# A change to a kernel

A Trainium2 kernel in raw Bass. Each change is traced through the code before it is run; then its result is given, and at the end why.

## The inputs

From the reference program:

~~~python
kernel_name = 'mk_gnn_preln_d1_gnn_r8_7851a4'
~~~

The reference program's inputs, by name, type and shape:

~~~text
x: float32 [12500, 128]
src: int32 [200000]
dst: int32 [200000]
L0_gnn_Wl0: float32 [128, 256]
L0_gnn_bl0: float32 [256]
L0_gnn_Wr0: float32 [128, 256]
L0_gnn_g0: float32 [256]
L0_gnn_b0: float32 [256]
L0_gnn_Wl1: float32 [256, 256]
L0_gnn_bl1: float32 [256]
L0_gnn_Wr1: float32 [256, 256]
L0_gnn_g1: float32 [256]
L0_gnn_b1: float32 [256]
L0_gnn_Wl2: float32 [256, 128]
L0_gnn_bl2: float32 [128]
L0_gnn_Wr2: float32 [256, 128]
~~~

## The kernel

This version passes the check below. Parts that the changes do not touch are left out, as marked.

~~~python
import concourse.bass as bass
from concourse import mybir
from contextlib import ExitStack
P = 128
NODES = 12500
EDGES = 200000
IN_C, HID, OUT_C = 128, 256, 128
EPS = 1e-5
BLOCKS = -(-NODES // P)
PADDED = BLOCKS * P
LAST_ROWS = NODES - (BLOCKS - 1) * P
TILES = -(-EDGES // P)
WALK = TILES + BLOCKS - 1
KCH = -(-WALK // P)
STEPS = KCH * P
# ... lines 16 to 24 stand in the diff
TAB_ROWS = STEPS
PAD_EDGES = TAB_ROWS * P - EDGES
BUCKETS = BLOCKS + 1
NO_NODE = 1 << 20
CH = 2 * P
CHUNKS = PADDED // CH
DEPTH = 4
WIDE = 8
GROUPS = 3
OUT_PARTS = 7
LAST_COLS = NODES - (CHUNKS - 1) * CH
def gnn_kernel(nc, x, src, dst, Wl0, bl0, Wr0, g0, b0, Wl1, bl1, Wr1, g1, b1, Wl2, bl2, Wr2, out):
# ... lines 37 to 41 left out
    ds = bass.ds
    ctx = ExitStack()
    with ctx:
        def sb(name, shape, dt=f32):
            return ctx.enter_context(nc.sbuf_tensor(name, shape, dt))
        def sem(name):
            return ctx.enter_context(nc.semaphore(name))
        def dram(name, shape, dt=f32):
            return nc.dram_tensor(name, shape, dt, kind="Internal").ap()
# ... lines 51 to 56 stand in the diff
        big = sb("big", [P, 3, PADDED])
        ring = sb("ring", [P, PER_IT, HID])
        onehot = sb("onehot", [P, PER_IT, P])
        idx_all = sb("idx_all", [P, STEPS], i32)
        rel_all = sb("rel_all", [P, STEPS])
        node_row = sb("node_row", [1, STEPS], i32)
        idx_now = sb("idx_now", [P, 2, HALF], i32)
        w0 = sb("w0", [P, 2, HID])
        w1 = sb("w1", [P, 2, 2, HID])
        w2 = sb("w2", [P, 2, 2 * OUT_C])
        cols = sb("cols", [P, 6, 2])
        bl2_col = sb("bl2_col", [P, 1])
# ... lines 69 to 71 left out
        ones = sb("ones", [P, P])
# ... lines 73 to 76 left out
        degrees = sb("degrees", [P, BLOCKS])
        firsts = sb("firsts", [P, KCH], i32)
        firsts_f = sb("firsts_f", [P, KCH])
        ends = sb("ends", [P, BLOCKS - 1])
# ... lines 81 to 84 left out
        stats = sb("stats", [P, 2 * CHUNKS, 6])
        rstd = sb("rstd", [P, BLOCKS])
        bn_mv = sb("bn_mv", [P, 2, 2])
        bn_scale = sb("bn_scale", [P, 2])
        bn_shift = sb("bn_shift", [P, 2])
        bn_tmp = sb("bn_tmp", [P, 2])
        outside = sb("outside", [P, 1], i32)
# ... lines 92 to 97 stand in the diff
        rel_f = big[:, 2, 3 * STEPS:4 * STEPS]
        starts_below = big[:, 2, 4 * STEPS:4 * STEPS + KCH * (BLOCKS - 1)].rearrange("p (c b) -> p c b", c=KCH)
        below = big[:, 2, 6 * STEPS:6 * STEPS + KCH * (BLOCKS - 1)].rearrange("p (c b) -> p c b", c=KCH)
        inside = big[:, 2, 4 * STEPS:5 * STEPS]
        src_by_edge, dst_by_edge = (big[:, 0, k * STEPS:(k + 1) * STEPS].bitcast(i32) for k in range(2, 4))
        bucket_i = big[:, 0, 4 * STEPS:5 * STEPS].bitcast(i32)
        bucket = big[:, 0, 5 * STEPS:6 * STEPS]
        sort_area = big[:, 0, 6 * STEPS:6 * STEPS + 8 * P].rearrange("p (k n) -> p k n", n=P)
        in_bucket, counts, base, before, earlier, bucket_no = (sort_area[:, k, 0:BUCKETS] for k in range(6))
# ... lines 107 to 110 left out
        ln_area = ring[:, 0:2, :].rearrange("p a c -> p (a c)")
        mv = ln_area[:, 0:2 * BLOCKS].rearrange("p (b s) -> p b s", s=2)
        nbias = ln_area[:, 2 * BLOCKS:3 * BLOCKS]
        x_nat = big[:, 1, :].rearrange("p (b f) -> p b f", f=IN_C)
        ps = ctx.enter_context(nc.psum_tensor("ps", [P, 8, 512], f32))
# ... lines 116 to 142 left out
        s_edgeT = sem("s_edgeT")
        s_edges = sem("s_edges")
# ... lines 145 to 154 left out
        s_tables = sem("s_tables")
        s_zero = sem("s_zero")
        s_idx = sem("s_idx")
        s_half = sem("s_half")
        s_rows = [sem(f"s_rows{k}") for k in range(PER_IT // PART)]
        s_hot = sem("s_hot")
        s_sum = sem("s_sum")
        s_acc = sem("s_acc")
        s_late_idx = sem("s_late_idx")
# ... lines 164 to 176 left out
        s_z = sem("s_z")
        s_bnst = sem("s_bnst")
        s_bnvar = sem("s_bnvar")
        s_bnsd = sem("s_bnsd")
# ... lines 181 to 194 stand in the diff
        s_finT = sem("s_finT")
        s_res = sem("s_res")
        s_out = sem("s_out")
        def chunks_of(u, depth=DEPTH):
            return CHUNKS // depth + (1 if u < CHUNKS % depth else 0)
        def each_chunk(eng, body, depth=DEPTH, before=None):
            turns = CHUNKS // depth
            for g in range(GROUPS if before else 1):
                first, last = (g * turns // GROUPS, (g + 1) * turns // GROUPS) if before else (0, turns)
                if before:
                    before(g)
                if g == 0:
                    for u in range(depth):
                        body(u, u, 0)
                with eng.Fori(max(first, 1), last) as t:
                    for u in range(depth):
                        body(t * depth + u, u, t)
            body(CHUNKS - 1, 0, turns)
# ... lines 213 to 218 stand in the diff
        def last_chunk(n):
            return isinstance(n, int) and n == CHUNKS - 1
        def if_irregular(eng):
            eng.wait_ge(s_outside, 1)
            return eng.If(nc.values_load(outside[0:1, 0:1], engines=[eng.engine], min_val=0, max_val=STEPS * P) > 0)
        block = ctx.enter_context(nc.Block())
        @block.sync
        def _(sp):
# ... lines 227 to 235 left out
            for g in range(GROUPS):
                first, end = (2 * n for n in group(g))
                full = min(end, BLOCKS - 1)
                sp.dma_start(x_nat[:, first:full, :],
                             x[first * P:full * P, :].rearrange("(b p) f -> p b f", p=P)).then_inc(s_x[g], 16)
            sp.dma_start(x_nat[0:LAST_ROWS, BLOCKS - 1, :], x[(BLOCKS - 1) * P:NODES, :]).then_inc(s_x[GROUPS - 1], 16)
            with if_irregular(sp):
                flat = [tab.rearrange("t e -> (t e)") for tab in (src_tab, dst_tab)]
                full = PAD_EDGES // P
                left = PAD_EDGES - full * P
                for k, (tab, edges) in enumerate(zip(flat, (src, dst))):
                    sp.dma_start(tab[0:EDGES].rearrange("(a n) -> a n", a=16),
                                 edges.rearrange("(a n) -> a n", a=16)).then_inc(s_tabs, 16)
                    sp.dma_start(tab[EDGES:EDGES + full * P].rearrange("(a n) -> a n", n=P),
                                 pads[0:full, k, :]).then_inc(s_tabs, 16)
# ... lines 251 to 253 left out
                with nc.allow_non_contiguous_dma(reason="only for edges that come unsorted"):
                    for tab, to in ((src_tab, src_by_edge), (dst_tab, dst_by_edge)):
                        sp.dma_start(to, tab[0:TAB_ROWS, :].rearrange("t e -> e t")).then_inc(s_by_edge, 16)
# ... lines 257 to 265 left out
            def store_h0(n, u, t):
                sp.wait_ge(s_h0, (n + 1) * 2)
                sp.dma_start(tb0[:, ds(n * 2, 2), :],
                             h0_stage[:, u, :].rearrange("p (j f) -> p j f", j=2)).then_inc(s_h0_out[u], 16)
            each_chunk(sp, store_h0, WIDE)
            for u in range(WIDE):
                sp.wait_ge(s_h0_out[u], 16 * chunks_of(u, WIDE))
            sp.sem_inc(s_tables, 1)
            sp.wait_ge(s_summed, 1)
            sp.dma_start(degree_dram.rearrange("(a n) -> a n", a=1), big[0:1, 2, :]).then_inc(s_degree_out, 16)
            sp.wait_ge(s_degree_out, 16)
            sp.dma_start(degrees[:, :], degree_dram.rearrange("(p j) -> p j", j=BLOCKS)).then_inc(s_degree, 16)
            sp.wait_ge(s_inv, 1)
            sp.dma_start(inverse_dram.rearrange("(p j) -> p j", j=BLOCKS), degrees[:, :]).then_inc(s_inv_out, 16)
            sp.wait_ge(s_inv_out, 16)
            for g in range(GROUPS):
                first, end = (CH * n for n in group(g))
# ... lines 283 to 312 stand in the diff
                sp.wait_ge(s_res, end // 2)
                full = min(end, BLOCKS - 1)
                sp.dma_start(out[first * P:full * P, :].rearrange("(b p) f -> p b f", p=P),
                             x_nat[:, first:full, :]).then_inc(s_out, 16)
            sp.dma_start(out[body_rows:NODES, :], x_nat[0:LAST_ROWS, BLOCKS - 1, :]).then_inc(s_out, 16)
            sp.wait_ge(s_out, 16 * (OUT_PARTS + 1))
        @block.gpsimd
        def _(pool):
# ... lines 321 to 324 left out
            pool.memset(x_nat[:, BLOCKS - 1, :], 0.0).then_inc(s_pads, 1)
# ... lines 326 to 328 left out
            pool.iota(block_end[:, :], [[P, BLOCKS - 1]], base=P, channel_multiplier=0, **f).then_inc(s_const, 1)
            pool.iota(block_no[:, :], [[1, BLOCKS - 1]], base=0, channel_multiplier=0, **f).then_inc(s_const, 1)
            pool.iota(step_no[:, :], [[P, KCH]], base=0, channel_multiplier=1, **f).then_inc(s_const, 1)
            pool.memset(ones[:, :], 1.0).then_inc(s_const, 1)
            with if_irregular(pool):
                with pool.Fori(0, TAB_ROWS) as t:
                    pool.wait_ge(s_place, t + 1)
                    pool.sem_inc(s_begin, 1)
                    for k, tab in enumerate((src_tab, dst_tab)):
# ... lines 338 to 342 left out
                pool.sem_inc(s_order, 1)
# ... lines 344 to 349 left out
                        ).then_inc(s_nat, 16)
            pool.wait_ge(s_edges, 2)
            pool.memset(big[:, 2, :], 0.0).then_inc(s_zero, 1)
# ... lines 353 to 369 stand in the diff
                            out=ring[:, 0, 0:width], out_offset=None, in_=table[layer][:, :],
                            in_offset=bass.IndirectOffsetOnAxis(ap=idx_now[:, 0, 0:1].bitcast(u32), axis=0),
                        ).then_inc(s_late_rows, 16)
        @block.scalar
        def _(act):
            for k, w in enumerate((Wl0, Wr0)):
                act.dma_start(w0[:, k, :], w).then_inc(s_weights, 16)
            for k, w in enumerate((Wl1, Wr1)):
                act.dma_start(w1[:, k], w.rearrange("(k p) n -> p k n", p=P)).then_inc(s_weights, 16)
            for k, w in enumerate((Wl2, Wr2)):
                act.dma_start(w2[:, :, k * OUT_C:(k + 1) * OUT_C],
                              w.rearrange("(k p) n -> p k n", p=P)).then_inc(s_weights, 16)
            with nc.allow_non_contiguous_dma(reason="vectors over the features"):
                for k, v in enumerate((bl0, g0, b0, bl1, g1, b1)):
                    act.dma_start(cols[:, k, :], v.rearrange("(m p) -> p m", p=P)).then_inc(s_weights, 16)
                act.dma_start(bl2_col[:, :], bl2.rearrange("(p a) -> p a", a=1)).then_inc(s_weights, 16)
            def group_sd(g):
                first, end = (2 * n for n in group(g))
                act.wait_ge(s_var, g + 1)
                nc.scalar.activation(rstd[:, first:end], rstd[:, first:end], ACT.Sqrt).then_inc(s_sd, 1)
                act.wait_ge(s_lncoef, g + 1)
            def normalise(n, u, t):
                wait(act, s_h0T, n - (WIDE - 1))
                wait(act, s_h0_out[u], t * 16)
                blocks, biases, scales = (a[:, ds(n * 2, 2)] for a in (x_nat, nbias, rstd))
                for j in range(2):
                    nc.scalar.activation(h0_stage[:, u, j * P:(j + 1) * P], blocks[:, j, :], ACT.Relu,
                                         bias=biases[:, j:j + 1], scale=scales[:, j:j + 1]).then_inc(s_h0, 1)
# ... lines 398 to 407 stand in the diff
            def evacuate_z(n, u, t):
                act.wait_ge(s_zmm, n + 1)
                z = big[:, 0:2, ds(n * CH, CH)]
                for m in range(2):
                    nc.scalar.activation(z[:, m, :], ps[:, u, m * CH:(m + 1) * CH], ACT.Identity,
                                         bias=cols[:, 0, m:m + 1]).then_inc(s_z, 1)
            each_chunk(act, evacuate_z, WIDE)
# ... lines 415 to 418 left out
            def relu_chunk(n, u, staged):
                z = big[:, 0:2, ds(n * CH, CH)]
                for m in range(2):
# ... lines 422 to 435 stand in the diff
            act.wait_ge(s_pmm, CHUNKS)
            stage_indices(2)
            act.wait_ge(s_summed, 3)
            def stage_result(n, u, t):
                wait(act, s_finT, n - (DEPTH - 1))
                nc.scalar.activation(h_stage[:, u, 0, :], big[:, 0, ds(n * CH, CH)], ACT.Copy).then_inc(s_fin, 1)
            each_chunk(act, stage_result)
        @block.tensor
        def _(pe):
            pe.sem_inc(s_sum, 2)
            pe.wait_ge(s_const, 6)
            pe.wait_ge(s_insides, 1)
            nc.tensor.matmul(ps[:, 0, 0:1], ones[:, :], inside_sum, start=True, stop=True).then_inc(s_total, 1)
            with if_irregular(pe):
                with pe.Fori(0, TAB_ROWS) as t:
                    pe.wait_ge(s_onehot, t + 1)
                    nc.tensor.matmul(ps[:, 0, 0:BUCKETS], ones[:, :], in_bucket, start=True, stop=True).then_inc(s_tally, 1)
                with pe.Fori(TAB_ROWS, 2 * TAB_ROWS) as t:
                    pe.wait_ge(s_onehot, t + 1)
                    nc.tensor.matmul(ps[:, 0, 0:BUCKETS], ones[:, :], in_bucket, start=True, stop=True)
                    nc.tensor.matmul(ps[:, 1, 0:BUCKETS], is_before, in_bucket, start=True, stop=True).then_inc(s_tally, 1)
                pe.wait_ge(s_cmp, KCH)
                for c in range(KCH):
                    last = nc.tensor.matmul(ps[:, 0, 0:BLOCKS - 1], ones[:, :], starts_below[:, c, :],
                                            start=(c == 0), stop=(c == KCH - 1))
                last.then_inc(s_counts, 1)
            pe.wait_ge(s_natf, 1)
            pe.wait_ge(s_outside, 1)
            for k, nat in enumerate((src_f, rel_f)):
                for c in range(KCH):
                    last = nc.tensor.transpose(ps[:, 4 * k + c // 4, (c % 4) * P:(c % 4 + 1) * P],
                                               nat[:, c * P:(c + 1) * P], ident[:, :])
                last.then_inc(s_edgeT, 1)
            def transpose_h0(n, u, t):
                pe.wait_ge(s_h0, (n + 1) * 2)
                wait(pe, s_h0ev, n - (WIDE - 1))
                for j in range(2):
                    last = nc.tensor.transpose(ps[:, u, j * P:(j + 1) * P], h0_stage[:, u, j * P:(j + 1) * P],
                                               ident[:, :])
                last.then_inc(s_h0T, 1)
            pe.wait_ge(s_edges, 2)
# ... lines 477 to 490 stand in the diff
                                                        start=True, stop=True)
                                continue
# ... lines 493 to 501 stand in the diff
                        second = ones[:, :] if layer == 0 else ring[:, 0, P:2 * P]
                        nc.tensor.matmul(ps[:, 0, P:2 * P], second, onehot[:, 0, :], start=True,
                                         stop=True).then_inc(s_late_sum, 1)
            sum_edges(0)
            pe.wait_ge(s_weights, 16 * 13)
            def z_mean_part(n, u):
                pe.wait_ge(s_mean, n + 1)
                for m in range(2):
                    last = nc.tensor.matmul(ps[:, u, m * CH:(m + 1) * CH], w0[:, 0, m * P:(m + 1) * P],
                                            big[:, 1, ds(n * CH, CH)], start=False, stop=True, skip_group_check=True)
                last.then_inc(s_zmm, 1)
            def z_chunk(n, u, t):
                wait(pe, s_z, (n - (WIDE - 1)) * 2)
                for m in range(2):
                    nc.tensor.matmul(ps[:, u, m * CH:(m + 1) * CH], w0[:, 1, m * P:(m + 1) * P],
                                     big[:, 0, ds(n * CH, CH)], start=(m == 0), stop=False, skip_group_check=True)
                if not isinstance(n, int) or n >= Z_LAG:
                    z_mean_part(n - Z_LAG, (u - Z_LAG) % WIDE)
            Z_LAG = 6
            pe.wait_ge(s_summed, 1)
            each_chunk(pe, z_chunk, WIDE)
# ... lines 523 to 529 stand in the diff
                    for k in range(2):
# ... lines 531 to 559 stand in the diff
                wait(pe, s_res, n - (DEPTH - 1))
                for j in range(2):
                    last = nc.tensor.transpose(ps[:, u, j * P:(j + 1) * P], h_stage[:, u, 0, j * P:(j + 1) * P],
                                               ident[:, :])
                last.then_inc(s_finT, 1)
            each_chunk(pe, transpose_result)
        @block.vector
        def _(dve):
            V = nc.vector
            done = {s_dve: 0, s_sort: 0}
            def link(ins, s=s_dve):
                done[s] += 1
# ... lines 572 to 577 stand in the diff
            dst_tiles = dst_nat.rearrange("p (c e) -> p c e", e=P)
            link(V.tensor_scalar(first_node[:, :], dst_tiles[:, :, 0], float(PADDED - P), None, ALU.min))
            def places_in_windows(last_one):
                for c in range(KCH):
# ... lines 582 to 586 left out
            link(V.scalar_tensor_tensor(out=inside, in0=rel_f, scalar=float(P), in1=inside, op0=ALU.is_lt, op1=ALU.mult))
            V.reduce_sum(inside_sum, inside, mybir.AxisListType.X).then_inc(s_insides, 1)
            dve.wait_ge(s_total, 1)
            V.tensor_scalar(outside[:, :], ps[:, 0, 0:1], -1.0, float(EDGES), ALU.mult, ALU.add).then_inc(s_outside, 1)
            with if_irregular(dve):
# ... lines 592 to 598 left out
                with dve.Fori(0, TAB_ROWS) as t:
                    V.tensor_scalar(in_bucket, bucket_no, bucket[:, ds(t, 1)], None, ALU.is_equal).then_inc(s_onehot, 1)
                    dve.wait_ge(s_tally, t + 1)
                    V.tensor_tensor(counts, counts, ps[:, 0, 0:BUCKETS], ALU.add).then_inc(s_tallied, 1)
# ... lines 603 to 605 left out
                with dve.Fori(TAB_ROWS, 2 * TAB_ROWS) as t:
# ... lines 607 to 609 left out
                    V.tensor_tensor(before, base, ps[:, 1, 0:BUCKETS], ALU.add).then_inc(s_tallied, 1)
                    dve.wait_ge(s_tallied, t * 4 - (4 * TAB_ROWS - TAB_ROWS - 1))
                    V.tensor_tensor(base, base, ps[:, 0, 0:BUCKETS], ALU.add)
                    V.tensor_tensor(earlier, before, in_bucket, ALU.mult).then_inc(s_tallied, 1)
# ... lines 614 to 620 left out
                    dve.sem_inc(s_place, 1)
# ... lines 622 to 628 left out
                link(V.tensor_scalar(ends[:, :], ps[:, 0, 0:BLOCKS - 1], 1.0, None, ALU.max), s_sort)
                link(V.tensor_tensor(ends[:, :], ends[:, :], block_no[:, :], ALU.add), s_sort)
                for c in range(KCH):
                    left = V.tensor_scalar(below[:, c, :], ends[:, :], step_no[:, c:c + 1], 0.0, ALU.is_le, ALU.add,
# ... lines 633 to 635 left out
                link(V.tensor_scalar(first_node[:, :], block_of[:, :], float(P), None, ALU.mult), s_sort)
                link(V.tensor_tensor(tile_no[:, :], step_no[:, :], block_of[:, :], ALU.subtract), s_sort)
                dve.sem_inc(s_ids, 1)
                dve.wait_ge(s_nat, 16 * 2 * KCH)
                places_in_windows(lambda ins: link(ins, s_sort))
            link(V.tensor_copy(first_node_i[:, :], first_node[:, :]))
# ... lines 642 to 651 stand in the diff
                def block_stats(into, blocks, count):
                    for j in range(count):
                        V.bn_stats(into[:, j, :], blocks[:, j, :]).then_inc(s_lnst, 1)
                with dve.Fori(first // DEPTH, end // DEPTH) as q:
                    block_stats(stats[:, ds(q * (2 * DEPTH), 2 * DEPTH), :], x_nat[:, ds(q * (2 * DEPTH), 2 * DEPTH), :],
                                2 * DEPTH)
                left = 2 * (end % DEPTH)
                block_stats(stats[:, 2 * end - left:2 * end, :], x_nat[:, 2 * end - left:2 * end, :], left)
                first, end = 2 * first, 2 * end
                dve.wait_ge(s_lnst, end)
                mean_g, half_diff, rstd_g, stats_g = mv[:, first:end, 0], mv[:, first:end, 1], rstd[:, first:end], stats[:, first:end]
                link(V.tensor_tensor(mean_g, stats_g[:, :, 1], stats_g[:, :, 4], ALU.add))
                link(V.tensor_scalar(mean_g, mean_g, 0.5, None, ALU.mult))
                link(V.tensor_tensor(half_diff, mean_g, stats_g[:, :, 4], ALU.subtract))
                link(V.tensor_tensor(half_diff, half_diff, half_diff, ALU.mult))
                link(V.tensor_tensor(rstd_g, stats_g[:, :, 2], stats_g[:, :, 5], ALU.add))
                link(V.scalar_tensor_tensor(out=rstd_g, in0=rstd_g, scalar=1.0 / IN_C, in1=half_diff,
                                            op0=ALU.mult, op1=ALU.add))
                V.tensor_scalar(rstd_g, rstd_g, EPS, None, ALU.add).then_inc(s_var, 1)
                dve.wait_ge(s_sd, g + 1)
                link(V.reciprocal(rstd_g, rstd_g))
                V.scalar_tensor_tensor(out=nbias[:, first:end], in0=mean_g, scalar=-1.0, in1=rstd_g,
                                       op0=ALU.mult, op1=ALU.mult).then_inc(s_lncoef, 1)
            def keep_h0T(n, u, t):
# ... lines 676 to 681 stand in the diff
                dve.wait_ge(s_h0, 2 * end)
                V.memset(big[:, 1, first * CH:end * CH], 0.0).then_inc(s_zero, 1)
            dve.wait_ge(s_node_row, 16)
# ... lines 685 to 705 stand in the diff
                    V.tensor_tensor(sums, sums, step[:, 0:P], ALU.add).then_inc(s_acc, 1)
                else:
                    first = 1 if layer == 0 else 0
                    sums = big[:, first:first + 2, ds(node, P)]
                    V.tensor_tensor(sums, sums, step.rearrange("p (m c) -> p m c", m=2), ALU.add).then_inc(s_acc, 1)
            def nodes_of(first, count):
                _, values = nc.values_load_multi_w_load_instructions(
                    node_row[0:1, ds(first, count)], engines=[mybir.EngineType.DVE],
                    min_val=0, max_val=PADDED - P,
# ... lines 715 to 741 stand in the diff
                            V.scalar_tensor_tensor(out=onehot[:, 0, :], in0=iota_row[:, :], scalar=rel,
                                                   in1=big[:, 2, ds(node, P)], op0=ALU.is_equal,
                                                   op1=ALU.mult).then_inc(s_late_hot, 1)
                        dve.wait_ge(s_late_sum, count)
                        sections, step = (slice(0, 1), ps[:, 0, 0:P]) if layer == 2 else \
                            (slice(1, 3) if layer == 0 else slice(0, 2), ps[:, 0, 0:2 * P])
                        sums = big[:, sections, ds(node, P)]
                        V.tensor_tensor(sums, sums, step.rearrange("p (m c) -> p m c", c=P), ALU.add).then_inc(s_late_acc, 1)
                        dve.wait_ge(s_late_acc, count)
                dve.sem_inc(s_summed, 1)
# ... lines 752 to 755 left out
            def chunk_stats(n):
                c = LAST_COLS if last_chunk(n) else CH
# ... lines 758 to 761 left out
            def mean_and_stats(n, u, t):
                both = big[:, 1:3, ds(n * CH, CH)]
                V.tensor_tensor(both[:, 0, :], both[:, 0, :], both[:, 1, :], ALU.mult).then_inc(s_mean, 1)
# ... lines 765 to 767 left out
            each_chunk(dve, mean_and_stats, WIDE, before=lambda g: dve.wait_ge(s_inv_all[g], 16))
            for n in range(CHUNKS - LAG, CHUNKS):
                dve.wait_ge(s_z, (n + 1) * 2)
                chunk_stats(n)
            def batch_norm(layer):
                dve.wait_ge(s_bnst, 2 * CHUNKS * (layer + 1))
# ... lines 774 to 776 left out
                V.tensor_scalar(bn_tmp[:, :], bn_mv[:, :, 1], EPS, None, ALU.add).then_inc(s_bnvar, 1)
                dve.wait_ge(s_bnsd, layer + 1)
                link(V.reciprocal(bn_tmp[:, :], bn_tmp[:, :]))
                link(V.tensor_tensor(bn_scale[:, :], bn_tmp[:, :], cols[:, 3 * layer + 1, :], ALU.mult))
                link(V.tensor_tensor(bn_tmp[:, :], bn_mv[:, :, 0], bn_scale[:, :], ALU.mult))
# ... lines 782 to 798 stand in the diff
            def keep_rows_2(n, u, t):
# ... lines 800 to 811 stand in the diff
                V.tensor_tensor(here, here, ps[:, u, 0:CH], ALU.add).then_inc(s_res, 1)
            each_chunk(dve, add_result)
_INS = ["x", "src", "dst", "L0_gnn_Wl0", "L0_gnn_bl0", "L0_gnn_Wr0", "L0_gnn_g0", "L0_gnn_b0", "L0_gnn_Wl1",
# ... lines 815 to 830 left out
~~~

## The check

Each version is built for the chip and then run in the instruction-level simulator with its race detector on. The run must end, and the outputs must be finite and agree with the reference within bounds. A version can fail by a data race, a semaphore race, a deadlock, NaN or inf, wrong values, a read of memory that it has not written, or a refusal by the build. The simulator fills memory that was never written with NaN and refuses most reads of bytes that still belong to an earlier tile.

## Change 1, to the kernel above

~~~diff
--- before.py
+++ after.py
@@ -16,9 +16,13 @@
 HALF = 8
 PER_IT = 2 * HALF
 PART = HALF // 2
-ITERS = -(-TILES // PER_IT)
-MAIN = ITERS * PER_IT
-LATE = STEPS - MAIN
+IN_TURN = (PER_IT, PER_IT - 1, PER_IT)
+ITERS = [-(-TILES // n) for n in IN_TURN]
+BASE = [sum(ITERS[:layer]) for layer in range(4)]
+MAIN = [n * t for n, t in zip(IN_TURN, ITERS)]
+LATE = [STEPS - m for m in MAIN]
+LATE_BASE = [sum(LATE[:layer]) for layer in range(3)]
+assert min(LATE) >= 0 and min(ITERS) >= BLOCKS
 FULL_C = TILES // P
 FULL_TILES = EDGES // P - FULL_C * P
 LEFT = EDGES % P
@@ -51,6 +55,7 @@
         src_tab = dram("src_tab", [TAB_ROWS, P], i32)
         dst_tab = dram("dst_tab", [TAB_ROWS, P], i32)
         node_dram = dram("node_dram", [STEPS], i32)
+        input_dram = [None, dram("input1", [CHUNKS, P, 2 * CH]), dram("input2", [CHUNKS, P, 2 * CH])]
         degree_dram = dram("degree_dram", [PADDED])
         inverse_dram = dram("inverse_dram", [PADDED])
         table = [dram("table0", [PADDED, IN_C]), dram("table1", [PADDED, HID]), dram("table2", [PADDED, OUT_C])]
@@ -92,6 +97,7 @@
         row_stage = ring[:, 0:2 * DEPTH, :].rearrange("p (u j) c -> p u j c", u=DEPTH)
         h0_stage = ring[:, 2 * DEPTH:4 * DEPTH, :]
         h_stage = ring[:, 2 * DEPTH:4 * DEPTH, :].rearrange("p (u j) c -> p u j c", u=DEPTH)
+        own_slot = [None, ring[:, PER_IT - 1, :].rearrange("p (k c) -> p k c", k=2), ring[:, PER_IT - 2:PER_IT, P:2 * P]]
         src_nat = big[:, 2, 0:STEPS].bitcast(i32)
         dst_nat = big[:, 2, STEPS:2 * STEPS].bitcast(i32)
         src_f = big[:, 2, 2 * STEPS:3 * STEPS]
@@ -181,14 +187,16 @@
         s_bn = sem("s_bn")
         s_h = sem("s_h")
         s_rowmm = sem("s_rowmm")
-        s_selfmm = sem("s_selfmm")
         s_rowev = sem("s_rowev")
-        s_selfev = sem("s_selfev")
+        s_bias = sem("s_bias")
+        s_input_out = [None] + [[sem(f"s_input{layer}_out{u}") for u in range(DEPTH)] for layer in (1, 2)]
+        s_own = sem("s_own")
+        s_own_acc = sem("s_own_acc")
         s_row_out = [sem(f"s_row_out{u}") for u in range(DEPTH)]
         s_h2 = sem("s_h2")
         s_pmm = sem("s_pmm")
         s_pev = sem("s_pev")
-        s_self2 = sem("s_self2")
+        s_bias2 = sem("s_bias2")
         s_p_out = [sem(f"s_p_out{u}") for u in range(DEPTH)]
         s_x_again = sem("s_x_again")
         s_fin = sem("s_fin")
@@ -213,6 +221,10 @@
         def group(g):
             turns = CHUNKS // WIDE
             return g * turns // GROUPS * WIDE, CHUNKS if g == GROUPS - 1 else (g + 1) * turns // GROUPS * WIDE
+        def in_half(layer, h):
+            return min(HALF, IN_TURN[layer] - h * HALF)
+        def half_free(layer, h, i):
+            return i * 2 + (2 * BASE[layer] + h + 1)
         def wait(eng, s, value):
             if not isinstance(value, int) or value > 0:
                 eng.wait_ge(s, value)
@@ -283,30 +295,38 @@
                 sp.dma_start(big[:, 2, first:end],
                              inverse_dram[first:end].rearrange("(a n) -> a n", a=1).to_broadcast([P, end - first])
                              ).then_inc(s_inv_all[g], 16)
-            tb1 = table[1].rearrange("(b p) f -> p b f", p=P)
-            def store_1(n, u, t):
-                sp.wait_ge(s_rowev, n + 1)
-                sp.dma_start(tb1[:, ds(n * 2, 2), :], row_stage[:, u]).then_inc(s_row_out[u], 16)
-            each_chunk(sp, store_1)
-            for u in range(DEPTH):
-                sp.wait_ge(s_row_out[u], 16 * chunks_of(u))
-            sp.sem_inc(s_tables, 1)
-            tb2 = table[2].rearrange("(b p) f -> p b f", p=P)
-            def store_2(n, u, t):
-                sp.wait_ge(s_pev, n + 1)
-                sp.dma_start(tb2[:, ds(n * 2, 2), :],
-                             row_stage[:, u, 0, :].rearrange("p (j f) -> p j f", j=2)).then_inc(s_p_out[u], 16)
-            each_chunk(sp, store_2)
-            for u in range(DEPTH):
-                sp.wait_ge(s_p_out[u], 16 * chunks_of(u))
-            sp.sem_inc(s_tables, 1)
             body_rows = (BLOCKS - 1) * P
-            for part in range(OUT_PARTS):
-                sp.wait_ge(s_sum, 2 + 2 * (2 * ITERS + 2 * (part + 1)))
-                first, end = (b * BLOCKS // OUT_PARTS for b in (part, part + 1))
-                full = min(end, BLOCKS - 1)
-                sp.dma_start(x_nat[:, first:full, :],
-                             x[first * P:full * P, :].rearrange("(b p) f -> p b f", p=P)).then_inc(s_x_again, 16)
+            def stores(layer, width, staged, rows_staged, rows_out):
+                to = table[layer].rearrange("(b p) f -> p b f", p=P)
+                def store(n, u, t):
+                    sp.wait_ge(staged, (n + 1) * 2)
+                    sp.dma_start(input_dram[layer][ds(n, 1)].rearrange("a p c -> p (a c)"),
+                                 h_stage[:, u].rearrange("p j c -> p (j c)")).then_inc(s_input_out[layer][u], 16)
+                    sp.wait_ge(rows_staged, n + 1)
+                    rows = row_stage[:, u] if width == CH else row_stage[:, u, 0, :].rearrange("p (j f) -> p j f", j=2)
+                    sp.dma_start(to[:, ds(n * 2, 2), :], rows).then_inc(rows_out[u], 16)
+                each_chunk(sp, store)
+                for u in range(DEPTH):
+                    sp.wait_ge(rows_out[u], 16 * chunks_of(u))
+                    sp.wait_ge(s_input_out[layer][u], 16 * chunks_of(u))
+                sp.sem_inc(s_tables, 1)
+            def load_own(layer, n, j):
+                sp.wait_ge(s_sum, half_free(layer, 1, n * 2 + j))
+                chunk = input_dram[layer][ds(n, 1)].rearrange("a p (k c) -> p (a k) c", k=2)
+                sp.dma_start(own_slot[layer], chunk[:, :, j * P:(j + 1) * P]).then_inc(s_own, 16)
+            stores(1, HID, s_h, s_rowev, s_row_out)
+            with sp.Fori(0, CHUNKS) as n:
+                for j in range(2):
+                    load_own(1, n, j)
+            stores(2, OUT_C, s_h2, s_pev, s_p_out)
+            with sp.Fori(0, CHUNKS - 1) as n:
+                for j in range(2):
+                    load_own(2, n, j)
+                sp.dma_start(x_nat[:, ds(n * 2, 2), :],
+                             x[ds(n * CH, CH), :].rearrange("(b p) f -> p b f", p=P)).then_inc(s_x_again, 16)
+            for j in range(2):
+                load_own(2, CHUNKS - 1, j)
+            sp.dma_start(x_nat[:, BLOCKS - 2, :], x[body_rows - P:body_rows, :]).then_inc(s_x_again, 16)
             sp.dma_start(x_nat[0:LAST_ROWS, BLOCKS - 1, :], x[body_rows:NODES, :]).then_inc(s_x_again, 16)
             for part in range(OUT_PARTS):
                 first, end = (b * BLOCKS // OUT_PARTS for b in (part, part + 1))
@@ -353,17 +373,17 @@
             for layer in range(3):
                 width = table[layer].shape[1]
                 pool.wait_ge(s_tables, layer + 1)
-                with pool.Fori(0, ITERS) as i:
+                with pool.Fori(0, ITERS[layer]) as i:
                     for h in range(2):
-                        pool.wait_ge(s_idx, i * 2 + (2 * ITERS * layer + h + 1))
+                        pool.wait_ge(s_idx, i * 2 + (2 * BASE[layer] + h + 1))
                         pool.sem_inc(s_half, 1)
-                        for j in range(HALF):
+                        for j in range(in_half(layer, h)):
                             pool.indirect_dma_start(
                                 out=ring[:, h * HALF + j, 0:width], out_offset=None, in_=table[layer][:, :],
                                 in_offset=bass.IndirectOffsetOnAxis(ap=idx_now[:, h, j:j + 1].bitcast(u32), axis=0),
                             ).then_inc(s_rows[(h * HALF + j) // PART], 16)
                 with if_irregular(pool):
-                    with pool.Fori(LATE * layer, LATE * (layer + 1)) as t:
+                    with pool.Fori(LATE_BASE[layer], LATE_BASE[layer] + LATE[layer]) as t:
                         pool.wait_ge(s_late_idx, t + 1)
                         pool.sem_inc(s_late_begin, 1)
                         pool.indirect_dma_start(
@@ -398,10 +418,11 @@
             each_chunk(act, normalise, WIDE, before=group_sd)
             act.wait_ge(s_h0T, CHUNKS)
             def stage_indices(layer):
-                with act.Fori(0, ITERS) as i:
+                with act.Fori(0, ITERS[layer]) as i:
                     for h in range(2):
-                        act.wait_ge(s_sum, i * 2 + (2 * ITERS * layer + h + 1))
-                        nc.scalar.activation(idx_now[:, h, :], idx_all[:, ds(i * PER_IT + h * HALF, HALF)],
+                        act.wait_ge(s_sum, half_free(layer, h, i))
+                        n = in_half(layer, h)
+                        nc.scalar.activation(idx_now[:, h, 0:n], idx_all[:, ds(i * IN_TURN[layer] + h * HALF, n)],
                                              ACT.Copy).then_inc(s_idx, 1)
             act.wait_ge(s_weights, 16 * 13)
             stage_indices(0)
@@ -422,14 +443,16 @@
                     nc.scalar.activation(h_stage[:, u, m, :], z[:, m, :], ACT.Relu,
                                          bias=bn_shift[:, m:m + 1], scale=bn_scale[:, m:m + 1]).then_inc(staged, 1)
             def relu_1(n, u, t):
-                wait(act, s_selfmm, n - (DEPTH - 1))
+                wait(act, s_rowmm, n - (DEPTH - 1))
+                wait(act, s_input_out[1][u], t * 16)
                 relu_chunk(n, u, s_h)
             batch_norm_sd(0)
             each_chunk(act, relu_1)
-            act.wait_ge(s_selfmm, CHUNKS)
+            act.wait_ge(s_rowmm, CHUNKS)
             stage_indices(1)
             def relu_2(n, u, t):
                 wait(act, s_pmm, n - (DEPTH - 1))
+                wait(act, s_input_out[2][u], t * 16)
                 relu_chunk(n, u, s_h2)
             batch_norm_sd(1)
             each_chunk(act, relu_2)
@@ -477,14 +500,19 @@
             each_chunk(pe, transpose_h0, WIDE)
             pe.wait_ge(s_h0ev, CHUNKS)
             def sum_edges(layer):
-                with pe.Fori(0, ITERS) as i:
+                def landed(part, i):
+                    count = [min(PART, IN_TURN[k] - part * PART) for k in range(3)]
+                    return i * (16 * count[layer]) + 16 * (count[layer] + sum(ITERS[k] * count[k] for k in range(layer)))
+                def turn(i, own):
                     for h in range(2):
-                        pe.wait_ge(s_hot, i * 2 + (2 * ITERS * layer + h + 1))
-                        pe.wait_ge(s_acc, i * PER_IT + (PER_IT * ITERS * layer + HALF * (h + 1)))
-                        for j in range(HALF):
+                        pe.wait_ge(s_hot, i * 2 + (2 * BASE[layer] + h + 1))
+                        pe.wait_ge(s_acc, i * PER_IT + (PER_IT * BASE[layer] + HALF * (h + 1)))
+                        if layer == 2 and h == 1:
+                            pe.wait_ge(s_own_acc, i + 1)
+                        for j in range(in_half(layer, h)):
                             k = h * HALF + j
                             if k % PART == 0:
-                                pe.wait_ge(s_rows[k // PART], i * (16 * PART) + 16 * PART * (ITERS * layer + 1))
+                                pe.wait_ge(s_rows[k // PART], landed(k // PART, i))
                             step = ps[:, k // 2, (k % 2) * 256:(k % 2) * 256 + 256]
                             if layer == 2:
                                 last = nc.tensor.matmul(step[:, 0:P], ring[:, k, 0:OUT_C], onehot[:, k, :],
@@ -493,9 +521,26 @@
                             second = ones[:, :] if layer == 0 else ring[:, k, P:2 * P]
                             nc.tensor.matmul(step[:, 0:P], ring[:, k, 0:P], onehot[:, k, :], start=True, stop=True)
                             last = nc.tensor.matmul(step[:, P:2 * P], second, onehot[:, k, :], start=True, stop=True)
+                        if h == 1 and own:
+                            pe.wait_ge(s_own, i * 16 + 16 * (BLOCKS * (layer - 1) + 1))
+                            to = ps[:, 7, 256:512]
+                            if layer == 1:
+                                for m in range(2):
+                                    for k in range(2):
+                                        last = nc.tensor.matmul(to[:, m * P:(m + 1) * P], w1[:, 1, k, m * P:(m + 1) * P],
+                                                                own_slot[1][:, k, :], start=(k == 0), stop=(k == 1))
+                            else:
+                                for k in range(2):
+                                    last = nc.tensor.matmul(to[:, P:2 * P], w2[:, k, OUT_C:2 * OUT_C],
+                                                            own_slot[2][:, k, :], start=(k == 0), stop=(k == 1))
                         last.then_inc(s_sum, 1)
+                with pe.Fori(0, BLOCKS if layer else ITERS[0]) as i:
+                    turn(i, layer > 0)
+                if layer and ITERS[layer] > BLOCKS:
+                    with pe.Fori(BLOCKS, ITERS[layer]) as i:
+                        turn(i, False)
                 with if_irregular(pe):
-                    with pe.Fori(LATE * layer, LATE * (layer + 1)) as t:
+                    with pe.Fori(LATE_BASE[layer], LATE_BASE[layer] + LATE[layer]) as t:
                         pe.wait_ge(s_late_rows, t * 16 + 16)
                         pe.wait_ge(s_late_hot, t + 1)
                         nc.tensor.matmul(ps[:, 0, 0:P], ring[:, 0, 0:P], onehot[:, 0, :], start=True, stop=True)
@@ -523,7 +568,7 @@
             for n in range(CHUNKS - Z_LAG, CHUNKS):
                 z_mean_part(n, n % WIDE)
             pe.wait_ge(s_z, 2 * CHUNKS)
-            def rows_and_self(n, u, t):
+            def rows_1(n, u, t):
                 pe.wait_ge(s_h, (n + 1) * 2)
                 wait(pe, s_rowev, n - (DEPTH - 1))
                 for j in range(2):
@@ -531,29 +576,19 @@
                         last = nc.tensor.matmul(ps[:, u, j * HID:(j + 1) * HID], h_stage[:, u, k, j * P:(j + 1) * P],
                                                 w1[:, 0, k, :], start=(k == 0), stop=(k == 1))
                 last.then_inc(s_rowmm, 1)
-                wait(pe, s_selfev, (n - (DEPTH - 1)) * 2)
-                for m in range(2):
-                    for k in range(2):
-                        last = nc.tensor.matmul(ps[:, 4 + u, m * CH:(m + 1) * CH], w1[:, 1, k, m * P:(m + 1) * P],
-                                                h_stage[:, u, k, :], start=(k == 0), stop=(k == 1))
-                last.then_inc(s_selfmm, 1)
-            each_chunk(pe, rows_and_self)
+            each_chunk(pe, rows_1)
             pe.wait_ge(s_rowev, CHUNKS)
-            pe.wait_ge(s_selfev, 2 * CHUNKS)
             sum_edges(1)
             def rows_2(n, u, t):
                 pe.wait_ge(s_h2, (n + 1) * 2)
-                wait(pe, s_self2, n - (DEPTH - 1))
+                wait(pe, s_pev, n - (DEPTH - 1))
                 for j in range(2):
                     for k in range(2):
-                        nc.tensor.matmul(ps[:, u, j * OUT_C:(j + 1) * OUT_C], h_stage[:, u, k, j * P:(j + 1) * P],
-                                         w2[:, k, 0:OUT_C], start=(k == 0), stop=(k == 1))
-                for k in range(2):
-                    last = nc.tensor.matmul(ps[:, 4 + u, 0:CH], w2[:, k, OUT_C:2 * OUT_C], h_stage[:, u, k, :],
-                                            start=(k == 0), stop=(k == 1))
+                        last = nc.tensor.matmul(ps[:, u, j * OUT_C:(j + 1) * OUT_C], h_stage[:, u, k, j * P:(j + 1) * P],
+                                                w2[:, k, 0:OUT_C], start=(k == 0), stop=(k == 1))
                 last.then_inc(s_pmm, 1)
             each_chunk(pe, rows_2)
-            pe.wait_ge(s_self2, CHUNKS)
+            pe.wait_ge(s_pev, CHUNKS)
             sum_edges(2)
             def transpose_result(n, u, t):
                 pe.wait_ge(s_fin, n + 1)
@@ -572,6 +607,7 @@
                 ins.then_inc(s, 1)
                 dve.wait_ge(s, done[s])
             dve.sem_inc(s_acc, PER_IT)
+            dve.sem_inc(s_own_acc, 1)
             dve.wait_ge(s_const, 6)
             link(V.tensor_scalar(ident[:, :], iota_row[:, :], part_col[:, 0:1], None, ALU.is_equal))
             dve.wait_ge(s_dst, 48)
@@ -642,10 +678,6 @@
             dve.sem_inc(s_windows, 1)
             dve.wait_ge(s_src, 48)
             V.tensor_copy(src_f, src_nat).then_inc(s_natf, 1)
-            flat_ps = ps[:, :, :].rearrange("p a b -> p (a b)")
-            for k, to in enumerate((idx_all, rel_all)):
-                dve.wait_ge(s_edgeT, k + 1)
-                V.tensor_copy(to[:, :], flat_ps[:, k * 2048:k * 2048 + STEPS]).then_inc(s_edges, 1)
             def layer_norm(g):
                 dve.wait_ge(s_x[g], 32 if g == GROUPS - 1 else 16)
                 first, end = group(g)
@@ -676,6 +708,10 @@
                 dve.wait_ge(s_h0T, n + 1)
                 V.tensor_copy(big[:, 0, ds(n * CH, CH)], ps[:, u, 0:CH]).then_inc(s_h0ev, 1)
             layer_norm(0)
+            flat_ps = ps[:, :, :].rearrange("p a b -> p (a b)")
+            for k, to in enumerate((idx_all, rel_all)):
+                dve.wait_ge(s_edgeT, k + 1)
+                V.tensor_copy(to[:, :], flat_ps[:, k * 2048:k * 2048 + STEPS]).then_inc(s_edges, 1)
             each_chunk(dve, keep_h0T, WIDE, before=lambda g: layer_norm(g + 1) if g + 1 < GROUPS else None)
             for g in range(GROUPS):
                 first, end = group(g)
@@ -685,21 +721,21 @@
             dve.wait_ge(s_zero, GROUPS + 1)
             def hot(layer, i, h, j, node):
                 if j == 0:
-                    dve.wait_ge(s_sum, i * 2 + (2 * ITERS * layer + h + 1))
+                    dve.wait_ge(s_sum, half_free(layer, h, i))
                 k = h * HALF + j
-                rel = rel_all[:, ds(i * PER_IT + k, 1)]
+                rel = rel_all[:, ds(i * IN_TURN[layer] + k, 1)]
                 if layer == 0:
                     ins = V.tensor_scalar(onehot[:, k, :], iota_row[:, :], rel, None, ALU.is_equal)
                 else:
                     ins = V.scalar_tensor_tensor(out=onehot[:, k, :], in0=iota_row[:, :], scalar=rel,
                                                  in1=big[:, 2, ds(node, P)], op0=ALU.is_equal, op1=ALU.mult)
-                if j == HALF - 1:
+                if j == in_half(layer, h) - 1:
                     ins.then_inc(s_hot, 1)
             def accumulate(layer, i, h, j, node):
                 if j == 0:
-                    dve.wait_ge(s_sum, i * 2 + (2 * ITERS * layer + h + 3))
+                    dve.wait_ge(s_sum, half_free(layer, h, i) + 2)
                 k = h * HALF + j
-                dve.wait_ge(s_acc, i * PER_IT + (PER_IT * ITERS * layer + PER_IT + k))
+                dve.wait_ge(s_acc, i * PER_IT + (PER_IT * BASE[layer] + PER_IT + k))
                 step = ps[:, k // 2, (k % 2) * 256:(k % 2) * 256 + 256]
                 if layer == 2:
                     sums = big[:, 0, ds(node, P)]
@@ -715,27 +751,46 @@
                     skip_runtime_bounds_check_because="a window starts at a node or a block, and at most at PADDED - P")
                 return values
             def sum_edges(layer):
-                nodes = nodes_of(0, PER_IT)
+                n = IN_TURN[layer]
+                def hots(i, h, nodes):
+                    for j in range(in_half(layer, h)):
+                        hot(layer, i, h, j, nodes[h * HALF + j])
+                def turn(i, own, last=False):
+                    nodes = nodes_of(i * n, n if last else 2 * n)
+                    for h in range(2):
+                        for j in range(in_half(layer, h)):
+                            accumulate(layer, i, h, j, nodes[h * HALF + j])
+                            if not last:
+                                hot(layer, i + 1, h, j, nodes[n + h * HALF + j])
+                    if own:
+                        dve.wait_ge(s_acc, i * PER_IT + (PER_IT * BASE[layer] + PER_IT + n))
+                        part = ps[:, 7, 256:512]
+                        if layer == 1:
+                            sums = big[:, 0:2, ds(i * P, P)]
+                            V.tensor_tensor(sums, sums, part.rearrange("p (m c) -> p m c", m=2), ALU.add).then_inc(s_acc, 1)
+                        else:
+                            sums = big[:, 0, ds(i * P, P)]
+                            V.tensor_tensor(sums, sums, part[:, P:2 * P], ALU.add).then_inc(s_own_acc, 1)
+                            dve.wait_ge(s_own_acc, i + 2)
+                    elif n < PER_IT:
+                        dve.sem_inc(s_acc, PER_IT - n)
+                nodes = nodes_of(0, n)
                 for h in range(2):
-                    for j in range(HALF):
-                        hot(layer, 0, h, j, nodes[h * HALF + j])
-                with dve.Fori(0, ITERS - 1) as i:
-                    nodes = nodes_of(i * PER_IT, 2 * PER_IT)
-                    for h in range(2):
-                        for j in range(HALF):
-                            accumulate(layer, i, h, j, nodes[h * HALF + j])
-                            hot(layer, i + 1, h, j, nodes[PER_IT + h * HALF + j])
-                nodes = nodes_of(MAIN - PER_IT, PER_IT)
-                for h in range(2):
-                    for j in range(HALF):
-                        accumulate(layer, ITERS - 1, h, j, nodes[h * HALF + j])
-                dve.wait_ge(s_acc, PER_IT + PER_IT * ITERS * (layer + 1))
+                    hots(0, h, nodes)
+                turns = ITERS[layer]
+                with dve.Fori(0, min(BLOCKS, turns - 1)) as i:
+                    turn(i, layer > 0)
+                if turns - 1 > BLOCKS:
+                    with dve.Fori(BLOCKS, turns - 1) as i:
+                        turn(i, False)
+                turn(turns - 1, layer > 0 and turns == BLOCKS, last=True)
+                dve.wait_ge(s_acc, PER_IT + PER_IT * BASE[layer + 1])
                 with if_irregular(dve):
-                    with dve.Fori(0, LATE) as t:
-                        node = nodes_of(t + MAIN, 1)[0]
-                        count = t + (LATE * layer + 1)
-                        V.tensor_copy(idx_now[:, 0, 0:1], idx_all[:, ds(t + MAIN, 1)]).then_inc(s_late_idx, 1)
-                        rel = rel_all[:, ds(t + MAIN, 1)]
+                    with dve.Fori(0, LATE[layer]) as t:
+                        node = nodes_of(t + MAIN[layer], 1)[0]
+                        count = t + (LATE_BASE[layer] + 1)
+                        V.tensor_copy(idx_now[:, 0, 0:1], idx_all[:, ds(t + MAIN[layer], 1)]).then_inc(s_late_idx, 1)
+                        rel = rel_all[:, ds(t + MAIN[layer], 1)]
                         if layer == 0:
                             V.tensor_scalar(onehot[:, 0, :], iota_row[:, :], rel, None, ALU.is_equal).then_inc(s_late_hot, 1)
                         else:
@@ -782,17 +837,18 @@
                 V.tensor_tensor(bn_shift[:, :], cols[:, 3 * layer + 2, :], bn_tmp[:, :], ALU.subtract).then_inc(s_bn, 1)
             dve.wait_ge(s_weights, 16 * 13)
             batch_norm(0)
+            def put_bias(n, m, bias, done):
+                V.tensor_scalar(big[:, m, ds(n * CH, CH)].rearrange("p (j c) -> p j c", j=2),
+                                ones[:, :].rearrange("p (a c) -> p a c", a=1).to_broadcast([P, 2, P]), bias, None,
+                                ALU.mult).then_inc(done, 1)
             def keep_rows_1(n, u, t):
                 dve.wait_ge(s_rowmm, n + 1)
                 wait(dve, s_row_out[u], t * 16)
                 V.tensor_copy(row_stage[:, u].rearrange("p j c -> p (j c)"), ps[:, u, :]).then_inc(s_rowev, 1)
-                dve.wait_ge(s_selfmm, n + 1)
-                own = big[:, 0:2, ds(n * CH, CH)]
                 for m in range(2):
-                    V.tensor_scalar(own[:, m, :], ps[:, 4 + u, m * CH:(m + 1) * CH], cols[:, 3, m:m + 1],
-                                    None, ALU.add).then_inc(s_selfev, 1)
+                    put_bias(n, m, cols[:, 3, m:m + 1], s_bias)
             each_chunk(dve, keep_rows_1)
-            dve.wait_ge(s_selfev, 2 * CHUNKS)
+            dve.wait_ge(s_bias, 2 * CHUNKS)
             sum_edges(1)
             each_chunk(dve, lambda n, u, t: chunk_stats(n))
             batch_norm(1)
@@ -800,12 +856,11 @@
                 dve.wait_ge(s_pmm, n + 1)
                 wait(dve, s_p_out[u], t * 16)
                 V.tensor_copy(row_stage[:, u, 0, :], ps[:, u, 0:CH]).then_inc(s_pev, 1)
-                V.tensor_scalar(big[:, 0, ds(n * CH, CH)], ps[:, 4 + u, 0:CH], bl2_col[:, 0:1], None,
-                                ALU.add).then_inc(s_self2, 1)
+                put_bias(n, 0, bl2_col[:, 0:1], s_bias2)
             each_chunk(dve, keep_rows_2)
-            dve.wait_ge(s_self2, CHUNKS)
+            dve.wait_ge(s_bias2, CHUNKS)
             sum_edges(2)
-            dve.wait_ge(s_x_again, 16 * (OUT_PARTS + 1))
+            dve.wait_ge(s_x_again, 16 * (CHUNKS + 1))
             def add_result(n, u, t):
                 dve.wait_ge(s_finT, n + 1)
                 here = big[:, 1, ds(n * CH, CH)]
~~~

### Trace

1. The diff, hunk by hunk.
 - Constants: per-layer IN_TURN, ITERS, BASE, MAIN, LATE, LATE_BASE.
 - DRAM input1 and input2; own_slot views of ring.
 - Semaphores: s_bias, s_bias2, s_input_out, s_own and s_own_acc come; s_selfmm, s_selfev and s_self2 go.
 - Helpers in_half and half_free.
 - SP: stores now spill h_stage; load_own and the x reload follow.
 - Pool and ACT: per-layer counts and new relu waits.
 - PE: sum_edges gains own products in bank 7; rows_1 and rows_2 lose the self product.
 - DVE: s_own_acc seed, edge evacuation moved after layer_norm(0), rebuilt sum_edges, put_bias.

2. Constants. BLOCKS=98, TILES=1563, KCH=13, STEPS=1664, CHUNKS=49. ITERS=[98,105,98], BASE=[0,98,203,301], MAIN=[1568,1575,1568], LATE=[96,89,96], LATE_BASE=[0,96,185]. The assert holds. The last layer 1 turn reads steps 1560..1574, inside 1664.

3. Slots. In layer 1, in_half gives 8 and 7, so gathers fill ring 0..14 and own_slot[1] is ring 15. Layer 2 gathers write columns 0:128, and own_slot[2] is columns 128:256 of slots 14 and 15. The bytes are disjoint.

4. half_free on s_sum, seeded 2. Turn i, half h waits 2i+2B+h+1, which is the value after the same half of turn i-1. Layer 1 starts at 2+196=198; load_own(1) for tile 0 waits 198 and tile 1 waits 200. Layer 2 starts at 408, and tile 97 waits 602=2+2*(203+97). Each load therefore follows the previous turn's own matmul, because `last.then_inc(s_sum, 1)` sits on that matmul. One own load is in flight at a time, so s_own is unambiguous: layer 1 tile 0 is 16, tile 97 is 1568, and layer 2 tile 0 waits 1584.

5. Does the first own load overwrite h_stage slot 15 while it is in use? SP has waited for all rows_out and s_input_out of the layer. Rows out imply s_rowev, which implies s_rowmm, so the PE reads are over too. The DRAM writes of input1 have their full counts before the first read.

6. h_stage reuse. relu_1 at chunk n waits s_rowmm >= n-3 and s_input_out[1][u] >= 16t. For n=4, u=0 that is 1 and 16: both readers of chunk 0 are finished. The tail chunk 48 has u=0, t=12 and waits 192, the twelve earlier stores. relu_2 has the same form with s_pmm.

7. The spill layout is [p, (m c)] with 512 floats. The load splits it to k=2, c=256 and takes j*P..(j+1)*P, giving [P,2,128] against an equal destination. Grouping `(a k)` involves a dimension of size 1; the printed lines show no obstacle.

8. s_rows. Part 3 in layer 1 gets 3 gathers per turn. landed(3, 0) in layer 1 is 16*(3+98*4)=6320, meaning all 392 from layer 0 plus 3. In layer 2 it is 16*(4+392+315). These match the issued DMAs.

9. Bank 7. Layer 1 step k=14 uses columns 0:256 and own uses 256:512. Layer 2 uses 0:128 and 256:384 for steps 14 and 15, own 384:512. Each start=True clears bits over the whole bank, as the Trainium skill's PSUM page says, but earlier groups there are closed and each own pair is consecutive. No partial sum is left open when bits are cleared.

10. Does PE write bank 7 while DVE reads it? DVE's half 1 accumulation waits s_sum for both halves, own included. Turn i+1 half 1 of PE waits s_acc >= 16(i+1)+16B+16. In layer 1 a turn adds 15 accumulates plus one own add, so that value includes the own read. In layer 2 sixteen accumulates fill s_acc and s_own_acc >= i+1 covers the own add: seed 1, turn 1 waits 2. Banks stay separated.

11. DVE totals. Layer 1 runs 98 own turns, 6 plain ones and the final turn 104, each worth 16; the end wait is 16+16*203. Layer 2 runs 97 turns and turn 97 with own, as turns == BLOCKS. All counts meet.

12. Plain turns use `dve.sem_inc(s_acc, PER_IT - n)`, a sequencer increment that may land before step 14's own increment. Could a wait be met too early? Before step 14 the count is full-2. With only the sequencer increment it is full-1; no waiter in plain turns uses that value. PE uses the +8 and full marks, and the next accumulate uses full. The full mark needs both increments, whichever comes second. A stricter detector might still object.

13. Read-modify-write order on big. The own add waits s_acc at B-base+16+n, so all accumulates of its turn are done. The next accumulate waits the full count, or in layer 2 follows `dve.wait_ge(s_own_acc, i + 2)`. Overlapping windows are serialised.

14. put_bias overwrites z chunk n after s_rowmm >= n+1, behind s_h >= 2(n+1), so relu has read it. The broadcast of ones is [P,2,128] against the same output shape, and all operands are in SBUF. Every padded column gets the bias, then own and edge sums. Layer 2 writes section 0 only.

15. x reload. It writes big section 1 while layer 2 sums in section 0. All relu_2 reads precede, through s_h2 in stores(2). Pieces: 48 chunks, block 96, block 97, so 50 DMAs and 800 = 16*(49+1).

16. Moved evacuation. Does layer_norm(0) need anything behind s_edges? It waits s_x, s_lnst, s_sd and, through `link`, s_dve; ACT's Sqrt waits only s_var. PE's transpose_h0 and Pool's memset wait s_edges, which DVE reaches next. layer_norm writes stats, rstd and ring 0:2; ACT may begin ring 8:16. The pending PE transposes read big section 2 and ident and write ps, so nothing overlaps on the printed lines. Lines 107 to 110 are left out.

17. Removed waits. pe.wait s_selfev guarded banks 4..7, no longer written by rows_1. s_self2 becomes s_pev, the only PSUM reader in rows_2. Before sum_edges(1), bank 4..7 reads ended with s_z.

18. Deadlock around a turn. PE turn t half 1 needs hots issued in DVE turn t-1, the own add t-1, and load t after turn t-1. None needs turn t. SP's stores(2) follows 98 loads, which end at turn 97.

19. Forecast: no fault found. The riskiest new access is the own product in bank 7 beside the edge steps, closed by the s_acc full mark and s_own_acc. The residual doubt is the bare sem_inc on s_acc. The version is expected to pass.

Verdict before the run: it passes the check (chance of passing: 83 in 100).

### Result

The version passed the check.

## Why change 1 passed

A near version failed with a data race:

~~~text
PsumBankConflict: PSUM bank conflict (core 0): PE WRITE(ps) and the earlier DVE READ(ps) both use PSUM bank 7, partitions 0-31, and nothing orders them: the earlier instruction is DVE instruction #7139 and engine PE is only synchronized with DVE instructions through #7138.
Prior Instruction I-7639 : DVE TensorTensor out=[dt.float32@big_set:R[DVE_tmp_7644][[37632, 128], [1, 128]]] in=[dt.float32@big_set:R[DVE_tmp_7644][[37632, 128], [1, 128]], dt.float32@ps_set+3968:[[4096, 128], [1, 128]]] op=AluOpType.add  update:S[s_own_acc]++1
[cut]
~~~

From that version to this one:

~~~diff
--- before.py
+++ after.py
@@ -508,4 +508,6 @@
                         pe.wait_ge(s_hot, i * 2 + (2 * BASE[layer] + h + 1))
                         pe.wait_ge(s_acc, i * PER_IT + (PER_IT * BASE[layer] + HALF * (h + 1)))
+                        if layer == 2 and h == 1:
+                            pe.wait_ge(s_own_acc, i + 1)
                         for j in range(in_half(layer, h)):
                             k = h * HALF + j
@@ -529,5 +531,4 @@
                                                                 own_slot[1][:, k, :], start=(k == 0), stop=(k == 1))
                             else:
-                                pe.wait_ge(s_own_acc, i + 1)
                                 for k in range(2):
                                     last = nc.tensor.matmul(to[:, P:2 * P], w2[:, k, OUT_C:2 * OUT_C],
~~~

The place most easily broken is PSUM bank 7 in layer 2. Edge steps 14 and 15 write its columns 0:128 and 256:384, the own product writes 384:512, and DVE's own add reads 384:512.

In layer 1 the own add increments `s_acc`, so PE's half 1 wait on the full mark covers it. In layer 2 the sixteen edge adds alone fill that mark and the own add increments `s_own_acc`. The full mark can therefore be met while the own add of the previous turn still reads bank 7.

This version puts `pe.wait_ge(s_own_acc, i + 1)` under `if layer == 2 and h == 1:`, before the first matmul of the half. Seeded with 1, it needs 2 at turn 1, which is turn 0's own add.

The near version had the same wait only before the own matmuls, after steps 14 and 15. The message prints the DVE read at `ps_set+3968`, which is 7*512+384, with `update:S[s_own_acc]++1`, and PE synchronised one DVE instruction short. The PE instruction is not printed; it is likely the step 14 matmul.

The deciding rule is per bank, not per column. The message applies it, and the Trainium skill's PSUM page states it per bank and 32-partition quadrant, with disjoint columns colliding as well.

On a chip. No chip run of this version is shown, and a pass in the simulator leaves that open.

The trace in hindsight. The forecast was right. Step 10 decided it: it separated the layer 1 count, 15 edge adds plus one own add, from the layer 2 count, 16 edge adds with the own add on `s_own_acc`, and gave turn 1 the value 2. Step 9 had laid out the bank 7 columns correctly. Step 10 did not stress that the wait must stand before step 14's matmul rather than before the own matmul, which is the near version's whole fault. The pass settles, for the checker, step 12's doubt over the bare `sem_inc` on `s_acc` and step 7's over the `(a k)` grouping. Step 16 rested partly on left-out lines.

To carry over, when a new product shares a PSUM bank and quadrant with existing steps and its reader counts on its own semaphore: check that the writer waits on that semaphore, or on one that implies it, before its first write to any column of that bank and quadrant, not just before the new product.
